# A change to a kernel

A Trainium2 kernel in raw Bass. Each change is traced through the code before it is run; then its result is given, and at the end why.

## The inputs

The reference program's inputs, by name, type and shape:

~~~text
L0_attn_x: float32 [8, 256, 128]
L0_attn_w_qkv: float32 [384, 128]
L0_attn_w_out: float32 [128, 128]
L0_ffn_w_gate_w: float32 [128, 8]
L0_ffn_w_gate_b: float32 [8]
L0_ffn_W1: float32 [8, 128, 32]
L0_ffn_b1: float32 [8, 32]
L0_ffn_W2: float32 [8, 32, 128]
L0_ffn_b2: float32 [8, 128]
L1_attn_w_kv_down: float32 [128, 128]
L1_attn_w_kv_up: float32 [128, 2048]
L1_attn_w_q: float32 [128, 1024]
L1_attn_w_out: float32 [1024, 128]
L1_ffn_w_in: float32 [512, 128]
L1_ffn_w_out: float32 [128, 256]
L1_ffn_w1: float32 [512, 128]
L1_ffn_w2: float32 [8, 128, 256]
L1_ffn_wg: float32 [2, 128]
L1_ffn_we: float32 [8, 128]
L1_ffn_gb: float32 [2]
L1_ffn_eb: float32 [8]
~~~

## The kernel

This version passes the check below. Parts that the changes do not touch are left out, as marked.

~~~python
from contextlib import ExitStack
import concourse.bass as bass
from concourse import mybir
F32 = mybir.dt.float32
F32R = mybir.dt.float32r
BF16 = mybir.dt.bfloat16
ALU = mybir.AluOpType
ACT = mybir.ActivationFunctionType
AX_X = mybir.AxisListType.X
B, S, D = 8, 256, 128
C = S // 128
NT = B * C
LH, LD = 16, 8
E = 8
SUB = 32
K_TOP = S // 2
NH, HD = 16, 64
NP = NH // 2
HID = 256
LN_EPS = 1e-5
EPS = 1e-6
KV = LH * (LD + 1) * LD
CUTS = dict(hid=1024, exp=2048)
CHUNK = sum(CUTS.values()) // NT
PARTS = (slice(0, 2), slice(2, 6), slice(6, NT))
NK = B * NP
UW = D + 1
RING = 4
EXPERT_BANKS = (4, 5, 7, 4)
KEYS_BANKS = (7, 5, 3, 5)
LATE = 5
AWAKE = 10
GATE = (slice(0, C * (B - 2)), slice(C * (B - 2), NT))
GATE_STEP = NP * (B - 2) + 4
GATE_PARTS = (4, 6, 2, 5, 6, 7)
GATE_LINKS = sum(GATE_PARTS)
def build(nc, x_in, wqkv0, wout0, wgate0, bgate0, w1_0, b1_0, w2_0, b2_0, wcut, wf_in, wgate1, bgate1, wdt_in, wraw_in,
          c_ident, c_identb, c_causal, c_maskneg, c_expand, c_rows, c_desc, out):
    with ExitStack() as ctx:
        def sb(name, shape, dt=F32):
            return ctx.enter_context(nc.sbuf_tensor(name, shape, dt))
        def sem(name):
            return ctx.enter_context(nc.semaphore(name))
        X = sb("X", [128, NT, D])
        wqkv = sb("wqkv", [128, 3 * D])
        wo0 = sb("wo0", [128, D])
        wg0 = sb("wg0", [128, E])
        bg0 = sb("bg0", [128, E])
        w1a = sb("w1a", [128, 2, 128])
        b1a = sb("b1a", [128, 2])
        w2a = sb("w2a", [128, 2, D])
        b2a = sb("b2a", [B * E, D])
        wstage = sb("wstage", [128, 2, CHUNK])
        whi, wlo = (sb(n, [128, NT * CHUNK], F32R) for n in ("whi", "wlo"))
        at, parts = 0, {}
        for name, cols in CUTS.items():
            parts[name] = (whi[:, at:at + cols], wlo[:, at:at + cols])
            at += cols
        whic, wloc = (w[:, :].rearrange("p (k c) -> p k c", k=NT) for w in (whi, wlo))
        (wh_hi, wh_lo), (we_hi, we_lo) = (parts[n] for n in ("hid", "exp"))
        wdt = sb("wdt", [128, D])
        fold = sb("fold", [128, 1 + NP])
        A_hi, A_lo, N_hi, N_lo = (sb(n, [128, NH * D], F32R) for n in ("A_hi", "A_lo", "N_hi", "N_lo"))
        kvT = sb("kvT", [128, 2, NP, D])
        made32 = sb("made32", [128, 2, 4, D])
        wf = sb("wf", [128, 2 * D])
        wg1 = sb("wg1", [128, 10])
        bg1 = sb("bg1", [128, 10])
        ident = sb("ident", [128, 128])
        identb = sb("identb", [128, 128], BF16)
        causal = sb("causal", [128, 128])
        maskneg = sb("maskneg", [128, 128], BF16)
        ones = sb("ones", [128, 128])
        expand = sb("expand", [B * E, B, 2 * 128], BF16)
        rows = sb("rows", [B * E, B])
        desc = sb("desc", [128, E])
        stats = sb("stats", [128, NT, 6])
        mv = sb("mv", [128, NT, 2])
        veps = sb("veps", [128, NT])
        rstd = sb("rstd", [128, NT])
        neghalf = sb("neghalf", [128, NT])
        rstd3 = rstd[:, :, None]
        shift = sb("shift", [128, NT])
        xn = sb("xn", [128, C, D])
        xn2 = sb("xn2", [128, C, D])
        xT = sb("xT", [128, S])
        oT = sb("oT", [128, S])
        early = sb("early", [128, 4160])
        mid = sb("mid", [128, 2 * 2 * 512])
        kv = early[:, 0:3 * KV].rearrange("p (n a) -> p n a", n=3)
        qk = early[:, 3 * KV:3 * KV + C * 2 * D].rearrange("p (c a) -> p c a", c=C)
        mul = mid[:, 0:KV]
        ex = mid[:, KV:KV + C * 2 * D].rearrange("p (c a) -> p c a", c=C)
        v9 = mid[:, KV + C * 2 * D:KV + C * 2 * D + C * (LD + 1) * LH].rearrange("p (c e h) -> p c e h", c=C, e=LD + 1)
        neg = sb("neg", [128, 2 * D])
        den0 = sb("den0", [128, LH])
        o0 = sb("o0", [128, C, D])
        gate = sb("gate", [128, NT, E])
        ga, gb_, gc, gd = (sb(f"g{i}", [128, NT, E]) for i in range(4))
        gm = sb("gm", [128, NT, 1])
        gs = sb("gs", [128, NT, 1])
        dsum = sb("dsum", [128, C * E])
        route = sb("route", [128, C, B, E])
        rank = [sb(f"rank{i}", [B * E, S]) for i in range(2)]
        top8 = sb("top8", [B * E, 8])
        selb = sb("selb", [B * E, S], BF16)
        self32 = sb("self32", [128, S])
        hs = early[:, 0:B * 2 * S].rearrange("p (b n t) -> p b n t", b=B, n=2)
        hm = mid[:, 0:4 * S].rearrange("p (r n t) -> p r n t", r=2, n=2)
        b2b = mid[:, 4 * S:4 * S + B * D].rearrange("p (b d) -> p b d", b=B)
        x2_hi, x2_lo = sb("x2_hi", [128, B, S], F32R), sb("x2_lo", [128, B, S], F32R)
        q_hi, q_lo = (sb(n, [128, RING, 2, S], F32R) for n in ("q_hi", "q_lo"))
        x1T = sb("x1T", [128, B, S])
        x1n = kvT[:, 1, 0:C, :]
        bx = x1T
        def x1n_of(b):
            return xn if b == B - 1 else x1n
        U = sb("U", [128, RING * C * 4 * UW])
        u129 = U[:, :].rearrange("p (r c h d) -> p r c h d", r=RING, c=C, h=4)
        wraw = U[:, 0:4 * NH * HD].rearrange("p (n a) -> p n a", n=4)
        wk_raw, wv_raw = wraw[:, 0, :], wraw[:, 1, :]
        wq_raw, wo_raw = (wraw[:, n, :].rearrange("p (k a) -> p k a", k=NP) for n in (2, 3))
        warm = sb("warm", [1, 1])
        pT = sb("pT", [128, 2, 3 * S])
        negm = sb("negm", [128, 2, C, 2, 32])
        rden = sb("rden", [128, 2, 2, C, 1])
        x3_hi, x3_lo = x2_hi, x2_lo
        prod = early[:, 0:2048].rearrange("p (c e d) -> p c e d", c=C, e=E)
        th = early[:, 2080:3104].rearrange("p (n t) -> p n t", n=4)
        hgs = [t.rearrange("p (n t) -> p n t", n=4) for t in (early[:, 3104:4128], U[:, 0:1024])]
        hT_hi, hT_lo = (r[:, :, :, :].rearrange("p (n a) h t -> p n (a h) t", n=2) for r in (q_hi, q_lo))
        sums = mid[:, :].rearrange("p (c a) -> p c a", c=C)
        acc4 = sums[:, :, 0:512].rearrange("p c (e d) -> p c e d", e=4)
        acc2 = sums[:, :, 512:768].rearrange("p c (e d) -> p c e d", e=2)
        acc1 = sums[:, :, 768:896]
        PS = ctx.enter_context(nc.psum_tensor("PS", [128, 8, 512], F32))
        PSf = PS[:, :, :].rearrange("p k c -> p (k c)")
        Y = PS[:, 5:7, 0:C * UW].rearrange("p h (c d) -> p h c d", c=C)
        block = ctx.enter_context(nc.Block())
        names = """ld_x0 ld_x1 ld_x2 ld_w0 ld_wa ld_w1 ld_w2 ld_st0 ld_st1 ones w_split w_hi out_done
            s1_va s1_rs s3_va s3_rs s3_res nh s1_ms s1_sn s1_xn s1_xna s1_xn1 s1_x15 s1_va15 s1_rs15 s1_xT s1_xTs s1_qkv s1_rel s1_exp s1_vs s1_phi s1_kv s1_pre s1_mul
            s1_den s1_num s1_o s1_oT s1_oTs s1_pr s1_res s1_stat s1_mv s1_rs2 s1_sh s1_x1T s1_x1s s1_lg s1_vec
            s2_vec s2_d s2_e s2_rt s2_rT s2_sb s2_sel
            s3_b2 s3_c s3_cs s3_cx s3_h s3_g s3_m s3_ms s3_hm s3_o s3_xn s3_xT s3_xs s3_hi s3_lo s3_vec
            m_fc m_fold m_kv m_kvs m_p m_32 m_hi m_lo
            a_q a_qh a_ql a_s a_max a_mT a_mc a_st a_exp a_msk a_y a_rec a_half a_yn a_u a_us
            a3_va a3_rs a3_vec a3_xn a3_xT a3_hi a3_xs a3_lo a3_lg a3_lgs
            s5g_vec s5g_d s5g_e
            f_ha f_hb f_th f_th2 f_g f_ghi f_glo f_sh f_ex f_pr f_ad f_s1 f_y f_r1 f_e""".split()
        s = {n: sem(n) for n in names}
        apart_regs = []
        def wait_apart(eng, *waits):
            values = []
            for _, value in waits:
                if not isinstance(value, int):
                    own = eng.alloc_register(f"apart{len(apart_regs)}")
                    apart_regs.append(own)
                    eng.reg_mov(own, value)
                    value = own
                values.append(value)
            eng.wait_ge(s["ld_x0"], 16)
            for (name, _), value in zip(waits, values):
                eng.wait_ge(s[name], value)
        def chain(eng, name, base=0):
            count = [0]
            def link(ins, start=None, apart=False):
                count[0] += 1
                ins.then_inc(s[name], 1)
                value = (0 if start is None else start) + base + count[0]
                if apart:
                    wait_apart(eng, (name, value))
                else:
                    eng.wait_ge(s[name], value)
            return link, count
        def pipeline(eng, stages, per, total, peel, tail, last):
            def steps(b, count=per):
                for p in range(count):
                    for lag, stage in stages:
                        k = per * b + (p - lag)
                        if isinstance(k, int) and not 0 <= k < total:
                            continue
                        stage(k, (p - lag) % per, b + (p - lag) // per)
# ... lines 183 to 190 left out
        def chunks(eng, stages):
            for p in range(NT + 10):
                for lag, stage in stages:
                    k = p - lag
                    if 0 <= k < NT:
                        stage(k, k % C, k // C)
        def sequences(eng, stages):
            pipeline(eng, stages, 2, B, 2, 0, 1)
        def short(eng, stages):
            pipeline(eng, stages, 2, B, 2, 0, 3)
        def from_(k, n):
            return not isinstance(k, int) or k >= n
        def a_steps(eng, stages, first=-2, last=NK + 12):
            for i in range(first, last):
                for stage in stages:
                    stage(i)
# ... lines 207 to 217 left out
        def upto(n, most):
            return min(n, most) if isinstance(n, int) else n
        def mm3(pe, dst, w, m, start=True, stop=True, skip=False):
            pe.matmul(dst, w[0], m[1], start=start, stop=False, skip_group_check=skip)
            pe.matmul(dst, w[1], m[0], start=False, stop=False, skip_group_check=skip)
            return pe.matmul(dst, w[0], m[0], start=False, stop=stop, skip_group_check=skip)
        LG = PS[:, 4, 3 * D:4 * D].rearrange("p (n e) -> p n e", n=NT)
# ... lines 225 to 257 left out
        def made_part(i):
            return i // 4, 4 * (i % 4 // 2), i % 2
        def made_tiles(i):
            of_n, p0, e = made_part(i)
            pair = ((A_hi, A_lo), (N_hi, N_lo))[of_n]
            return [w[:, :].rearrange("p (k e a) -> p k e a", k=NP, e=2)[:, p0:p0 + 4, e, :] for w in pair]
        @block.gpsimd
        def _(pool):
# ... lines 266 to 272 left out
            def root(stage, n, T=slice(0, C)):
                pool.wait_ge(s[stage + "_va"], n)
                pool.tensor_tensor(rstd[:, T], veps[:, T], neghalf[:, T], ALU.pow).then_inc(s[stage + "_rs"], 1)
# ... lines 276 to 287 left out
            def cut_low(k, c, b):
                pool.wait_ge(s["w_hi"], k + 1)
                pool.tensor_tensor(wloc[:, k, :], wstage[:, c, :], whic[:, k, :].bitcast(F32), ALU.subtract).then_inc(s["w_split"], 1)
# ... lines 291 to 302 left out
            def shift0(part):
                T = PARTS[part]
                pool.tensor_scalar(shift[:, T], mv[:, T, 0], -1.0, None, ALU.mult).then_inc(s["s1_ms"], 1)
                pool.wait_ge(s["s1_ms"], part)
                pool.wait_ge(s["s1_rs"], part + 1)
                pool.tensor_tensor(shift[:, T], shift[:, T], rstd[:, T], ALU.mult).then_inc(s["s1_sn"], 1)
            def last_root(k, c, b):
                if k == 1:
                    root("s1", len(PARTS), PARTS[-1])
                    shift0(len(PARTS) - 1)
# ... lines 313 to 315 left out
            def root1(k, c, b):
# ... lines 317 to 321 left out
                T = slice(k - c, k + 1)
# ... lines 323 to 330 left out
            def made_low(i):
                pool.wait_ge(s["m_32"], i + 1)
                pool.wait_ge(s["m_hi"], i + 1)
                hi, lo = made_tiles(i)
                pool.tensor_tensor(lo, made32[:, i % 2], hi.bitcast(F32), ALU.subtract).then_inc(s["m_lo"], 1)
# ... lines 336 to 348 left out
            def causal_zeros(i):
                if not 0 <= i < NK:
                    return
                pool.wait_ge(s["a_exp"], i + 1)
                for blk in (pT[:, i % 2, 0:2 * S].rearrange("k (h q) -> k h q", h=2)[:, :, 0:128],
                            pT[:, i % 2, 2 * S:3 * S].rearrange("k (h q) -> k h q", h=2)):
                    last = pool.affine_select(out=blk, in_=blk, compare_op=ALU.is_ge, fill=0.0, base=0,
                                              pattern=[[0, 2], [1, 128]], channel_multiplier=-1)
                last.then_inc(s["a_msk"], 1)
            def choose(i):
                work, b = next_slot(i)
                if work == "spread" and b >= 2:
                    pool.wait_ge(s["s3_ms"], b - 1)
                    pool.wait_ge(s["s3_g"], b + 1)
                    pool.tensor_tensor(hm[:, b % 2], hm[:, b % 2], hs[:, b], ALU.mult).then_inc(s["s3_hm"], 1)
            def low_parts(i):
                work, b = next_slot(i)
                if work == "turn":
                    pool.wait_ge(s["s3_xs"], b)
                    pool.wait_ge(s["s3_hi"], b + 1)
                    pool.tensor_tensor(x2_lo[:, b, :], xT[:], x2_hi[:, b, :].bitcast(F32), ALU.subtract).then_inc(s["s3_lo"], 1)
                if work == "turn3":
                    pool.wait_ge(s["a3_xs"], b + 1)
                    pool.wait_ge(s["a3_hi"], b + 1)
                    pool.tensor_tensor(x3_lo[:, b, :], xT[:], x3_hi[:, b, :].bitcast(F32), ALU.subtract).then_inc(s["a3_lo"], 1)
            def root3(i):
                if i % NP == 0 and 0 < i <= NK:
                    root("a3", i // NP)
                if i % NP == 2 and i // NP < B - 1:
                    root("s3", i // NP + 2, slice(C, 2 * C))
            def add_constants(i):
                b, r = i // NP, i % NP
                if r == 5 and b + 2 < B:
                    constant(b + 2)
            def constant(b):
                pool.wait_ge(s["s3_cs"], b // 2 + 1 if b < B - 1 else 4)
                pool.tensor_tensor(Xb[:, b], Xb[:, b], bx[:, b, :].rearrange("p (c d) -> p c d", c=C), ALU.add).then_inc(s["s3_cx"], 1)
# ... lines 386 to 402 left out
        def _(act):
            def turned_output(k, c, b):
                act.wait_ge(s["s1_oT"], k + 1)
                if from_(k, 2):
                    act.wait_ge(s["s1_pr"], k - 1)
                act.copy(oT[:, 128 * c:128 * c + 128], PS[:, 6, 128:256]).then_inc(s["s1_oTs"], 1)
            def turned_tokens(k, c, b):
                act.wait_ge(s["s1_xT"], k + 1)
                if from_(k, 2):
                    act.wait_ge(s["s1_qkv"], k - 1)
                act.copy(xT[:, 128 * c:128 * c + 128], PS[:, 6, 0:128]).then_inc(s["s1_xTs"], 1)
            def exponentials(k, c, b):
                act.wait_ge(s["s1_qkv"], k + 1)
                act.activation(neg[:], PS[:, 7, 0:2 * D], ACT.Relu, scale=-1.0).then_inc(s["s1_rel"], 1)
                if from_(k, 2):
                    act.wait_ge(s["s1_kv"], k - 1)
                act.copy(v9[:, c, 0:LD, :], PS[:, 7, 2 * D:3 * D].rearrange("p (h e) -> p e h", h=LH)).then_inc(s["s1_vs"], 1)
                if from_(k, 2):
                    act.wait_ge(s["s1_phi"], k - 1)
                act.wait_ge(s["s1_rel"], k + 1)
                act.activation(ex[:, c, :], neg[:], ACT.Exp, scale=-1.0).then_inc(s["s1_exp"], 1)
            def cut_high(k, c, b):
                act.wait_ge(s[f"ld_st{c}"], 16 * (b + 1))
                act.copy(whic[:, k, :], wstage[:, c, :]).then_inc(s["w_hi"], 1)
            act.wait_ge(s["ones"], 1)
            act.activation(warm[:], ones[0:1, 0:1], ACT.Exp)
            def keys_values(i):
                act.wait_ge(s["m_kv"], i + 1)
                act.activation(kvT[:, i // 2, 4 * (i % 2):4 * (i % 2) + 4, :], PS[:, KEYS_BANKS[i], :].rearrange("p (k a) -> p k a", k=4),
                               ACT.Copy, scale=1.0 if i // 2 else float(HD) ** -0.5).then_inc(s["m_kvs"], 1)
            def first_keys(k, c, b):
                if k == NT - 1:
                    turned_sequence(B - 2)
                    keys_values(0)
            def second_keys(k, c, b):
                if k == NT - 1:
                    keys_values(1)
            def apply1a(k, c, b):
                if k < 2:
                    return
                for part, T in enumerate(PARTS):
                    if k == T.start:
                        act.wait_ge(s["s1_sn"], part)
                act.wait_ge(s["s1_xT"], k - 1)
                act.activation(xn[:, c, :], X[:, k, :], ACT.Identity, bias=shift[:, k:k + 1], scale=rstd[:, k:k + 1]).then_inc(s["s1_xna"], 1)
            def apply1b(k, c, b):
                if k >= NT - 3 or c == 0:
                    return
                normalise(b, c)
            def ending(k, c, b):
                if k == NT - 1:
                    turned_sequence(B - 3)
                    normalise(B - 2, 1)
            def last_but_one(k, c, b):
                if k == NT - 2:
                    normalise(B - 1, 0)
            def normalise(b, c):
                act.wait_ge(s["s1_sh"], b + 1)
                if b >= 1:
                    act.wait_ge(s["s1_x1T"], min(b, B - 2))
                if b == B - 1:
                    act.wait_ge(s["s1_xT"], NT)
                for j in range(c + 1):
                    n = C * b + j
                    last = act.activation(x1n_of(b)[:, j, :], X[:, n, :], ACT.Identity, bias=shift[:, n:n + 1], scale=rstd[:, n:n + 1])
                last.then_inc(s["s1_xn1"], 1)
            def turned_sequence(b):
                act.wait_ge(s["s1_x1T"], b + 1)
                act.copy(x1T[:, b, :].rearrange("p (c t) -> p c t", c=C), PS[:, 1:3, 3 * D:4 * D]).then_inc(s["s1_x1s"], 1)
            def turned1(k, c, b):
                if c == 1 and b < LATE:
                    turned_sequence(b)
            def turned1_late(k, c, b):
                if k == NT - 1:
                    turned_sequence(b)
            chunks(act, ((1, turned_tokens), (5, turned_output), (0, apply1a), (9, turned1), (1, exponentials), (8, apply1b), (2, cut_high),
                         (8, turned1_late), (4, ending), (5, first_keys), (7, last_but_one), (7, second_keys)))
            def gelu(b):
                act.wait_ge(s["s3_h"], b + 1)
                for half in range(2):
                    last = act.activation(hs[:, b, half, :], PS[:, b % 2, S * half:S * half + S], ACT.Gelu, bias=b1a[:, half:half + 1])
                last.then_inc(s["s3_g"], 1)
            def made_high(i):
                act.wait_ge(s["m_p"], i + 1)
                if i >= 2:
                    act.wait_ge(s["m_lo"], i - 1)
                ps = PS[:, 7 - i % 2, :].rearrange("p (k a) -> p k a", k=4)
                act.copy(made32[:, i % 2], ps).then_inc(s["m_32"], 1)
                act.copy(made_tiles(i)[0], ps).then_inc(s["m_hi"], 1)
            act.wait_ge(s["ld_w1"], 16 * 12)
            act.wait_ge(s["s2_d"], 1)
            act.activation(gb_[:], ga[:], ACT.Exp).then_inc(s["s2_e"], 1)
            keys_values(2)
            keys_values(3)
            made_high(0)
            made_high(1)
# ... lines 499 to 504 left out
            def high_tokens(b, bank):
                act.wait_ge(s["s3_xT"], b + 1)
                act.copy(x2_hi[:, b, :], PS[:, bank, 0:S]).then_inc(s["s3_hi"], 1)
# ... lines 508 to 514 left out
            def high_queries(i):
                k = i + 2
                if not 0 <= k < NK:
                    return
                act.wait_ge(s["a_q"], k + 1)
                if k >= RING:
                    act.wait_ge(s["a_st"], k - RING + 1)
                act.copy(q_hi[:, k % RING], PS[:, 0, :].rearrange("p (h t) -> p h t", h=2)).then_inc(s["a_qh"], 1)
            def exps(i):
                if not 0 <= i < NK:
                    return
                act.wait_ge(s["a_st"], i + 1)
                if i >= 2:
                    act.wait_ge(s["a_y"], i - 1)
                act.activation(pT[:, i % 2, :], PSf[:, 3 * 512:3 * 512 + 3 * S], ACT.Exp).then_inc(s["a_exp"], 1)
# ... lines 530 to 540 left out
            def keep_values(i):
                g = i + 2
                if not 0 <= g < NK:
                    return
                act.wait_ge(s["a_u"], g + 1)
                if g // 2 >= RING:
                    act.wait_ge(s["a_y"], 2 * (g // 2 - RING) + 2)
                act.copy(u129[:, g // 2 % RING, g % 2, :, 0:D], PS[:, 7, :].rearrange("p (h d) -> p h d", h=4)).then_inc(s["a_us"], 1)
            def copied_tokens(b):
                act.wait_ge(s["s3_xT"], b + 1)
                if b >= 2:
                    act.wait_ge(s["a3_lg"], b - 1)
                    act.wait_ge(s["a3_lo"], b - 1)
                act.copy(xT[:], PS[:, 7, 0:S]).then_inc(s["s3_xs"], 1)
                act.copy(x2_hi[:, b, :], PS[:, 7, 0:S]).then_inc(s["s3_hi"], 1)
            def turned3(b):
                act.wait_ge(s["a3_xT"], b + 1)
                act.wait_ge(s["s3_lo"], min(b + 2, B))
                if b >= 1:
                    act.wait_ge(s["a3_lg"], b)
                act.copy(xT[:], PS[:, 7, 0:S]).then_inc(s["a3_xs"], 1)
                act.copy(x3_hi[:, b, :], PS[:, 7, 0:S]).then_inc(s["a3_hi"], 1)
            def logits3(b):
                act.wait_ge(s["a3_lg"], b + 1)
                lg = PS[:, 7, 0:C * 10].rearrange("p (c e) -> p c e", c=C)
                act.copy(gateb[:, b, :, :], lg[:, :, 2:10])
                act.copy(gcb[:, b, :, 0:2], lg[:, :, 0:2]).then_inc(s["a3_lgs"], 1)
# ... lines 568 to 579 left out
            def gate_exp(n, i):
                act.wait_ge(s["s5g_d"], 2 * n + i + 1)
                act.activation((gb_, gd)[i][:, GATE[n], :], ga[:, GATE[n], :], ACT.Exp).then_inc(s["s5g_e"], 1)
            def tanh(b, par):
                act.wait_ge(s["f_ha"], b + 1)
                if from_(b, 1):
                    act.wait_ge(s["f_g"], b)
                act.activation(th, PS[:, 0:2, :].rearrange("p n (m t) -> p (n m) t", m=2), ACT.Tanh, scale=0.5).then_inc(s["f_th"], 1)
            def hidden_high(b, par):
                act.wait_ge(s["f_g"], b + 1)
                if from_(b, 2):
                    act.wait_ge(s["f_sh"], b - 1)
                act.copy(hT_hi[:, par, 2:4], hgs[par][:, 2:4]).then_inc(s["f_ghi"], 1)
            def gates(i):
                if i == GATE_STEP + 1:
                    gate_exp(0, 0)
                if i == GATE_STEP + 4:
                    gate_exp(0, 1)
            def beginning(i):
                if i == NK - 1:
                    tanh(0, 0)
# ... lines 601 to 618 left out
        def _(v):
            def statistics(k):
                return v.bn_stats(stats[:, k, :], X[:, k, :])
            def moments1(part):
                T = PARTS[part]
# ... lines 624 to 633 left out
            def moments(b, link, start, stage, at=0):
                for c in range(C):
                    last = v.bn_stats(stats[:, at + c, :], Xb[:, b, c, :])
                link(last, start, apart=True)
                for c in range(C):
                    last = v.bn_aggr(mv[:, at + c, :], stats[:, at + c, :])
                link(last, start)
                v.tensor_scalar(veps[:, at:at + C], mv[:, at:at + C, 1], LN_EPS, None, ALU.add).then_inc(s[stage + "_va"], 1)
            def normalised(b, stage, n, dst=xn, first=0, at=0):
                v.wait_ge(s[stage + "_rs"], n)
                for c in range(C):
                    last = v.tensor_scalar(dst[:, c, first:], Xb[:, b, c, first:], mv[:, at + c, 0:1], rstd[:, at + c:at + c + 1],
                                           ALU.subtract, ALU.mult)
                return last
            moments1(0)
            def apply1(k, c, b):
                if k == 0:
                    v.wait_ge(s["s1_rs"], 1)
                if k < 2:
                    v.tensor_scalar(xn[:, c, :], X[:, k, :], mv[:, k, 0:1], rstd3[:, k, :],
                                    ALU.subtract, ALU.mult).then_inc(s["s1_xn"], 1)
                if k in (1, 2):
                    moments1(k)
            def features(k, c, b):
                if from_(k, 2):
                    v.wait_ge(s["s1_kv"], k - 1)
                    v.wait_ge(s["s1_mul"], k - 1)
                v.wait_ge(s["s1_exp"], k + 1)
                v.scalar_tensor_tensor(out=qk[:, c, :], in0=PS[:, 7, 0:2 * D], scalar=0.0,
                                       in1=ex[:, c, :], op0=ALU.max, op1=ALU.add).then_inc(s["s1_phi"], 1)
            def times_queries(k, c, b):
                v.wait_ge(s["s1_pre"], k + 1)
                v.tensor_tensor(mul.rearrange("p (g e a) -> p g e a", g=3, e=3),
                                PS[:, 3 * c:3 * c + 3, 0:3 * D].rearrange("p g (e a) -> p g e a", e=3),
                                qk[:, c, 0:D][:, None, None, :].broadcast_to([128, 3, 3, D]), ALU.mult).then_inc(s["s1_mul"], 1)
            def sums(k, c, b):
                v.wait_ge(s["s1_mul"], k + 1)
                v.tensor_reduce(den0[:], mul[:, D * LD:].rearrange("p (n d) -> p n d", d=LD), AX_X, ALU.add).then_inc(s["s1_den"], 1)
                v.tensor_reduce(PS[:, 3 * c, 3 * D:4 * D], mul[:, 0:D * LD].rearrange("p (n d) -> p n d", d=LD), AX_X,
                                ALU.add).then_inc(s["s1_num"], 1)
            def guard(k, c, b):
                v.wait_ge(s["s1_den"], 3 * k + 1)
                v.tensor_scalar(den0[:], den0[:], EPS, None, ALU.max).then_inc(s["s1_den"], 1)
            def attention(k, c, b):
# ... lines 678 to 683 left out
                v.tensor_tensor(o0[:, c, :].rearrange("p (h e) -> p e h", h=LH),
                                PS[:, 3 * c, 3 * D:4 * D].rearrange("p (e h) -> p e h", e=LD),
                                den0[:][:, None, :].broadcast_to([128, LD, LH]), ALU.mult).then_inc(s["s1_o"], 1)
            def residual1(k, c, b):
                v.wait_ge(s["s1_pr"], k + 1)
                v.tensor_tensor(X[:, k, :], X[:, k, :], PS[:, 6, 2 * D:3 * D], ALU.add).then_inc(s["s1_res"], 1)
            def statistics1(k, c, b):
                if k < NT - 3:
                    v.wait_ge(s["s1_res"], k + 1)
                    statistics(k).then_inc(s["s1_stat"], 1)
            def last_statistics(k, c, b):
                if k >= NT - 3:
                    v.wait_ge(s["s1_res"], k + 1)
                    statistics(k).then_inc(s["s1_stat"], 1)
                    moments_of(k)
            def aggregate1(k, c, b):
                if k < NT - 3:
                    moments_of(k)
            def moments_of(k):
                v.wait_ge(s["s1_stat"], k + 1)
                v.bn_aggr(mv[:, k, :], stats[:, k, :]).then_inc(s["s1_mv"], 1)
            def last_tokens(k, c, b):
                if k == NT - 1:
                    v.wait_ge(s["s1_mv"], NT)
                    v.tensor_scalar(veps[:, k:], mv[:, k:, 1], LN_EPS, None, ALU.add).then_inc(s["s1_va15"], 1)
                    v.wait_ge(s["s1_rs15"], 1)
                    v.wait_ge(s["s1_xT"], NT)
                    v.tensor_scalar(xn[:, c, :], X[:, k, :], mv[:, k, 0:1], rstd3[:, k, :], ALU.subtract, ALU.mult).then_inc(s["s1_x15"], 1)
# ... lines 712 to 717 left out
            def over(t):
                return t[:].broadcast_to(wideE)
# ... lines 720 to 753 left out
            def choose(b, bank):
                v.wait_ge(s["s3_g"], b + 1)
                v.wait_ge(s["s3_m"], b + 1)
                v.tensor_tensor(hm[:, b % 2], PS[:, bank, :].rearrange("p (n t) -> p n t", n=2), hs[:, b], ALU.mult).then_inc(s["s3_hm"], 1)
            def residual_s3(b, bank):
                v.wait_ge(s["s3_o"], b + 1)
                if b >= 1:
                    v.wait_ge(s["s3_cx"], b)
                v.tensor_tensor(Xb[:, b, :, :], Xb[:, b, :, :], PS[:, bank, 0:S].rearrange("p (c d) -> p c d", c=C), ALU.add).then_inc(s["s3_res"], 1)
            def moments_s3(b):
                v.wait_ge(s["s3_res"], b + 1)
                link, count = chain(v, "s3_vec")
                moments(b, link, b * 2, "s3", C)
            def apply_s3(b):
                if b >= 1:
                    v.wait_ge(s["s3_xT"], b)
                normalised(b, "s3", b + 1, xn2, 1, C).then_inc(s["s3_xn"], 1)
            def low_tokens(b, bank):
                v.wait_ge(s["s3_hi"], b + 1)
                v.tensor_tensor(x2_lo[:, b, :], PS[:, bank, 0:S], x2_hi[:, b, :].bitcast(F32), ALU.subtract).then_inc(s["s3_lo"], 1)
# ... lines 774 to 779 left out
            def low_queries(i):
                k = i + 2
                if not 0 <= k < NK:
                    return
                v.wait_ge(s["a_qh"], k + 1)
                v.tensor_tensor(q_lo[:, k % RING], PS[:, 0, :].rearrange("p (h t) -> p h t", h=2), q_hi[:, k % RING].bitcast(F32),
                                ALU.subtract).then_inc(s["a_ql"], 1)
# ... lines 787 to 814 left out
            def moments3(b):
                link, count = chain(v, "a3_vec")
                v.wait_ge(s["a_yn"], NP * (b + 1))
                moments(b, link, b * 2, "a3")
            def apply3(b):
                if b >= 1:
                    v.wait_ge(s["a3_xT"], b)
                normalised(b, "a3", b + 1).then_inc(s["a3_xn"], 1)
            def low3(b):
                v.wait_ge(s["a3_hi"], b + 1)
                v.wait_ge(s["a3_lo"], b)
                v.tensor_tensor(x3_lo[:, b, :], PS[:, 7, 0:S], x3_hi[:, b, :].bitcast(F32), ALU.subtract).then_inc(s["a3_lo"], 1)
            def slot(i):
                work, b = next_slot(i)
                if work == "outputs":
                    residual_s3(b, 7)
# ... lines 831 to 841 left out
            def hidden(b, par):
                v.wait_ge(s["f_th"], b + 1)
                v.scalar_tensor_tensor(out=th, in0=th, scalar=1.0, in1=a_ps, op0=ALU.add, op1=ALU.mult).then_inc(s["f_th2"], 1)
            def hidden_gated(b, par):
                v.wait_ge(s["f_hb"], b + 1)
                if from_(b, 2):
                    v.wait_ge(s["f_ghi"], b - 1)
                    v.wait_ge(s["f_sh"], b - 1)
                v.wait_ge(s["f_th2"], b + 1)
                v.scalar_tensor_tensor(out=hgs[par], in0=th, scalar=0.5, in1=b_ps, op0=ALU.mult, op1=ALU.mult).then_inc(s["f_g"], 1)
            def hidden_low(b, par):
                v.wait_ge(s["f_ghi"], b + 1)
                v.tensor_tensor(hT_lo[:, par, 2:4], hgs[par][:, 2:4], hT_hi[:, par, 2:4].bitcast(F32), ALU.subtract).then_inc(s["f_glo"], 1)
            def gate_part(n, part):
                T = GATE[n]
# ... lines 857 to 861 left out
                def over(a, *shape):
                    return a.broadcast_to([128, nt, *shape])
                def first_max(vals, onehot):
                    link(v.tensor_reduce(top, vals, AX_X, ALU.max))
                    link(v.tensor_tensor(less, vals, over(top, E), ALU.is_equal))
                    link(v.tensor_tensor(less, less, over(desc[:, None, :], E), ALU.mult))
                    link(v.tensor_reduce(total, less, AX_X, ALU.max))
                    link(v.tensor_tensor(onehot, less, over(total, E), ALU.is_equal))
# ... lines 870 to 903 left out
            def gates(i):
                if i == GATE_STEP:
                    v.wait_ge(s["a3_lgs"], B - 2)
                for part, step in enumerate((0, 2, 3, 5, 6, 7)):
                    if i == GATE_STEP + step:
                        gate_part(0, part)
# ... lines 910 to 918 left out
            def weigh(b, c, n):
                k = 4 * b + 2 * c + n
                if n == 0 and from_(b, 1):
                    v.wait_ge(s["f_ad"], 2 * (C * (b - 1) + c) + 2)
                v.wait_ge(s["f_ex"], k + 1)
                v.tensor_tensor(prod[:, c, 4 * n:4 * n + 4, :], PS[:, EXPERT_BANKS[2 * c + n], :].rearrange("p (m d) -> p m d", m=4),
                                gateb[:, b, c, 4 * n:4 * n + 4][:, :, None].broadcast_to([128, 4, D]), ALU.mult).then_inc(s["f_pr"], 1)
            def final(b):
                v.wait_ge(s["f_s1"], C * b + C)
                v.wait_ge(s["f_sh"], b + 1)
                v.tensor_tensor(Xb[:, b, :, :], Xb[:, b, :, :], PS[:, 6, 0:S].rearrange("p (c d) -> p c d", c=C), ALU.add).then_inc(s["f_r1"], 1)
                v.wait_ge(s["f_r1"], b + 1)
                v.tensor_tensor(Xb[:, b, :, :], Xb[:, b, :, :], acc1, ALU.add).then_inc(s["f_y"], 1)
            for b in range(B - 1):
                if b == 1:
                    low3(B - 1)
                if b == B - 2:
                    hidden(B - 1, 1)
                    hidden_gated(B - 1, 1)
                weigh(b, 0, 0)
                if b + 2 < B:
                    hidden(b + 1, 1 - b % 2)
                if b == 0:
                    apply3(B - 1)
                if b >= 1:
                    final(b - 1)
                weigh(b, 0, 1)
                if b + 2 < B:
                    hidden_gated(b + 1, 1 - b % 2)
                if b == B - 2:
                    hidden_low(B - 1, 1)
                weigh(b, 1, 0)
                if b + 2 < B:
                    hidden_low(b + 1, 1 - b % 2)
                weigh(b, 1, 1)
                for part in {1: (0,), 2: (1, 2), 3: (3, 4, 5)}.get(b, ()):
                    if part == 0:
                        v.wait_ge(s["a3_lgs"], B)
                    gate_part(1, part)
            def add_weighed(c, n):
                b = B - 1
                v.wait_ge(s["f_ex"], 4 * b + 2 * c + n + 1)
                for e in range(4):
                    if e or n:
                        v.wait_ge(s["f_e"], 4 * n + e)
                    v.scalar_tensor_tensor(out=Xb[:, b, c, :], in0=PS[:, EXPERT_BANKS[2 * c + n], D * e:D * e + D],
                                           scalar=gateb[:, b, c, 4 * n + e:4 * n + e + 1], in1=Xb[:, b, c, :],
                                           op0=ALU.mult, op1=ALU.add).then_inc(s["f_e"] if n == 0 or e < 3 else s["f_y"], 1)
            weigh(B - 1, 0, 0)
            final(B - 2)
            weigh(B - 1, 0, 1)
            v.wait_ge(s["f_sh"], B)
            v.tensor_tensor(Xb[:, B - 1], Xb[:, B - 1], PS[:, 6, 0:S].rearrange("p (c d) -> p c d", c=C), ALU.add).then_inc(s["f_r1"], 1)
            v.wait_ge(s["f_r1"], B)
            add_weighed(1, 0)
            v.wait_ge(s["f_s1"], C * (B - 1) + 1)
            v.tensor_tensor(Xb[:, B - 1, 0], Xb[:, B - 1, 0], acc1[:, 0], ALU.add).then_inc(s["f_y"], 1)
            add_weighed(1, 1)
        @block.tensor
        def _(pe):
            def transposes(bank, src, sem_name):
                for c in range(C):
                    last = pe.transpose(PS[:, bank, 128 * c:128 * c + 128], src[:, c, :], ident[:])
                last.then_inc(s[sem_name], 1)
            def turn_output(k, c, b):
                pe.wait_ge(s["s1_o"], k + 1)
                if k >= 1:
                    pe.wait_ge(s["s1_res"], k)
                if k + 3 < NT:
                    pe.wait_ge(s["s1_xTs"], k + 4)
                if k >= 1:
                    pe.wait_ge(s["s1_oTs"], k)
                pe.transpose(PS[:, 6, 128:256], o0[:, c, :], ident[:]).then_inc(s["s1_oT"], 1)
            def turn_tokens(k, c, b):
                pe.wait_ge(s["s1_xn"] if k < 2 else s["s1_xna"], k + 1 if k < 2 else k - 1)
                if k >= 1:
                    pe.wait_ge(s["s1_xTs"], k)
                if k >= 5:
                    pe.wait_ge(s["s1_oTs"], k - 4)
                    pe.wait_ge(s["s1_res"], k - 4)
                pe.transpose(PS[:, 6, 0:128], xn[:, c, :], ident[:]).then_inc(s["s1_xT"], 1)
            def project1(k, c, b):
                pe.wait_ge(s["s1_xTs"], k + 1)
                if k >= 1:
                    pe.wait_ge(s["s1_phi"], k)
                pe.matmul(PS[:, 7, 0:3 * D], xT[:, 128 * c:128 * c + 128], wqkv[:], start=True, stop=True).then_inc(s["s1_qkv"], 1)
            def project_output(k, c, b):
                pe.wait_ge(s["s1_oTs"], k + 1)
                if k + 4 < NT:
                    pe.wait_ge(s["s1_xTs"], k + 5)
                pe.matmul(PS[:, 6, 2 * D:3 * D], oT[:, 128 * c:128 * c + 128], wo0[:], start=True, stop=True).then_inc(s["s1_pr"], 1)
            def sums_of(k, c, b, g):
                w, dst = slice(3 * D * g, 3 * D * g + 3 * D), PS[:, 3 * c + g, 0:3 * D]
                if c == 0:
                    return pe.matmul(dst, causal[:], kv[:, b % 2, w], start=True, stop=True)
                return pe.matmul(dst, causal[:], kv[:, 2, w], start=False, stop=True, skip_group_check=True)
            def states(k, c, b):
                pe.wait_ge(s["s1_kv"], k + 1)
                if k == 0:
                    pe.wait_ge(s["ld_wa"], 16 * 3)
                if k >= 2:
                    pe.wait_ge(s["s1_mul"], k - 1)
                if c == 0 and k >= 8:
                    pe.wait_ge(s["s1_x1s"], k // 2 - 3)
                sums_of(k, c, b, 1)
                sums_of(k, c, b, 2)
            def states0(k, c, b):
                if k >= 2:
                    pe.wait_ge(s["s1_o"], k - 1)
                sums_of(k, c, b, 0).then_inc(s["s1_pre"], 1)
            def carry(k, c, b):
                if c == 1:
                    pe.wait_ge(s["s1_kv"], k)
                    if k >= 2:
                        pe.wait_ge(s["s1_mul"], k - 1)
                    for g in (1, 2, 0):
                        if g == 0 and k >= 2:
                            pe.wait_ge(s["s1_o"], k - 1)
                        pe.matmul(PS[:, 3 * c + g, 0:3 * D], ones[:], kv[:, b % 2, 3 * D * g:3 * D * g + 3 * D],
                                  start=True, stop=False, skip_group_check=True)
            def keep_awake(bank, count):
                for _ in range(count):
                    pe.matmul(PS[:, bank, 0:128], ones[:], ones[:], start=True, stop=True)
            def awake(k, c, b):
                if k < 2:
                    keep_awake(5, 5)
            pe.wait_ge(s["ones"], 1)
            keep_awake(5, AWAKE)
            pe.wait_ge(s["ld_w0"], 16 * 2)
            def logits1(bs):
                pe.wait_ge(s["s1_mul"], NT)
                for b in bs:
                    pe.wait_ge(s["s1_x1s"], b + 1)
                    for j in range(C):
                        last = pe.matmul(LG[:, C * b + j, :], x1T[:, b, 128 * j:128 * j + 128], wg0[:], start=True, stop=True)
                    last.then_inc(s["s1_lg"], 1)
            def turn_sequence(b):
                pe.wait_ge(s["s1_xn1"], b + 1)
                pe.wait_ge(s["s1_mul"], min(2 * b + 7, NT - 1))
                if b >= 1:
                    pe.wait_ge(s["s1_x1s"], b)
                for j in range(C):
                    if C * b + j == NT - 1:
                        pe.wait_ge(s["s1_x15"], 1)
                    last = pe.transpose(PS[:, 1 + j, 3 * D:4 * D], x1n_of(b)[:, j, :], ident[:])
                last.then_inc(s["s1_x1T"], 1)
            def turn1(k, c, b):
                if c == 1 and b < LATE:
                    turn_sequence(b)
            def turn1_late(k, c, b):
                if k == NT - 1:
                    turn_sequence(b)
                    keep_awake(0, 3)
            def keys_values(i):
                if i == 3:
                    pe.wait_ge(s["m_kvs"], 2)
                w = (wk_raw, wv_raw)[i // 2]
                for t in range(4):
                    o = 128 * (4 * (i % 2) + t)
                    last = pe.matmul(PS[:, KEYS_BANKS[i], 128 * t:128 * t + 128], w[:, o:o + 128], wdt[:], start=True, stop=True)
                last.then_inc(s["m_kv"], 1)
            def first_keys(k, c, b):
                if k == NT - 1:
                    pe.wait_ge(s["ld_w2"], 16 * 6)
                    pe.wait_ge(s["m_fold"], 5)
                    pe.wait_ge(s["s1_phi"], NT)
                    keys_values(0)
                    turn_sequence(B - 3)
                    pe.wait_ge(s["s1_mul"], NT)
                    keys_values(1)
                    logits1((0,))
                    turn_sequence(B - 2)
            def project_first(k, c, b):
                if k == NT - 1:
                    logits1((1,))
            def project_last(k, c, b):
                if k == NT - 1:
                    logits1(range(2, B - 1))
            chunks(pe, ((5, turn_output), (5, project_first), (1, turn_tokens), (3, states), (5, project_output), (3, states0), (1, project1), (9, turn1), (2, carry),
                        (1, awake), (4, first_keys), (8, turn1_late), (5, project_last)))
            def hidden0(b):
                if b >= 2:
                    pe.wait_ge(s["s3_g"], b - 1)
                for half in range(2):
                    last = pe.matmul(PS[:, b % 2, S * half:S * half + S], w1a[:, half, :], x1T[:, b, :], start=True, stop=True)
                last.then_inc(s["s3_h"], 1)
            def multiplied(i):
                pe.wait_ge(s["m_kvs"], 2 if i < 2 else 4)
                if i >= 2:
                    pe.wait_ge(s["m_hi"], i - 1)
                of_n, p0, e = made_part(i)
                h = slice(HD * e, HD * e + HD)
                for t in range(4):
                    w, m = (kvT[h, 1, p0 + t, :], wo_raw[h, p0 + t, :]) if of_n else (wq_raw[h, p0 + t, :], kvT[h, 0, p0 + t, :])
                    last = pe.matmul(PS[:, 7 - e, 128 * t:128 * t + 128], w, m, start=True, stop=True)
                last.then_inc(s["m_p"], 1)
            pe.wait_ge(s["ld_w1"], 16 * 12)
            pe.wait_ge(s["s1_oTs"], NT)
            pe.wait_ge(s["s1_res"], NT)
            logits1((B - 1,))
            pe.wait_ge(s["s1_o"], NT)
            keys_values(2)
            keys_values(3)
            multiplied(0)
            multiplied(1)
            hidden0(0)
            hidden0(1)
            for c in range(C):
                pe.wait_ge(s["s2_rt"], c + 1)
                last = pe.transpose(PS[0:B * E, 2, 128 * c:128 * c + 128], route[:, c, :, :].rearrange("p b e -> p (b e)"), ident[:])
            last.then_inc(s["s2_rT"], 1)
            keep_awake(4, 10)
            for i in range(2, 8):
                hidden0(i)
                multiplied(i)
            keep_awake(5, 12)
            pe.wait_ge(s["w_split"], NT)
            pe.wait_ge(s["s3_b2"], 2)
            pe.wait_ge(s["s2_sb"], 1)
            def spread(b, bank):
                for half in range(2):
                    last = pe.matmul(PS[:, bank, S * half:S * half + S], expand[:, b, 128 * half:128 * half + 128], selb[:], start=True, stop=True)
                last.then_inc(s["s3_m"], 1)
            def constants(b, bank, at):
                for c in range(C):
                    t = slice(128 * c, 128 * c + 128)
                    last = pe.matmul(PS[:, bank, at + 128 * c:at + 128 * c + 128], self32[:, t], b2b[:, b, :], start=(c == 0 and at == 0),
                                     stop=False, skip_group_check=True)
                return last
            def outputs0(b, bank):
                pe.wait_ge(s["s3_hm"], b + 1)
                for c in range(C):
                    t = slice(128 * c, 128 * c + 128)
                    for half in range(2):
                        last = pe.matmul(PS[:, bank, t], hm[:, b % 2, half, t], w2a[:, half, :], start=(half == 0 and b > 0), stop=(half == 1),
                                         skip_group_check=(b == 0))
                last.then_inc(s["s3_o"], 1)
            def turn_s3(b, bank):
                pe.wait_ge(s["s3_xn"], b + 1)
                transposes(bank, xn2, "s3_xT")
            spread(0, 3)
            pe.wait_ge(s["s2_sel"], 1)
            constants(0, 5, 0)
            pe.wait_ge(s["m_hi"], 8)
            spread(1, 7)
            outputs0(0, 5)
            pe.wait_ge(s["s3_g"], B)
            constants(1, 0, 0)
            for b in range(2, B - 1):
                last = constants(b, (b - 1) // 2, S * ((b - 1) % 2))
                if b % 2 == 0:
                    last.then_inc(s["s3_c"], 1)
            constants(B - 1, 6, 0).then_inc(s["s3_c"], 1)
            keep_awake(3, 4)
            turn_s3(0, 4)
            keep_awake(3, 6)
            pe.wait_ge(s["s3_lo"], 1)
            pe.wait_ge(s["m_lo"], 8)
            def project(i):
                k = i + 2
                if not 0 <= k < NK:
                    return
                b, p = k // NP, k % NP
                if k >= 1:
                    pe.wait_ge(s["a_ql"], k)
                if p == 0:
                    pe.wait_ge(s["s3_hi"], b + 1)
                    pe.wait_ge(s["s3_lo"], b + 1)
                for h in range(2):
                    w = slice(D * (2 * p + h), D * (2 * p + h) + D)
                    last = mm3(pe, PS[:, 0, S * h:S * h + S], (A_hi[:, w], A_lo[:, w]), (x2_hi[:, b, :], x2_lo[:, b, :]))
                last.then_inc(s["a_q"], 1)
            def scores(i):
                k = i + 1
                if not 0 <= k < NK:
                    return
                b, r = k // NP, k % RING
                pe.wait_ge(s["a_qh"], k + 1)
                if k >= 1:
                    pe.wait_ge(s["a_mc"], k)
                for bank, c in ((1, 1), (2, 0)):
                    keys = 128 * (c + 1)
                    for h in range(2):
                        pe.matmul(PS[:, bank, keys * h:keys * h + keys], q_hi[:, r, h, 128 * c:128 * c + 128], x2_hi[:, b, 0:keys],
                                  start=(h == 0), stop=False, skip_group_check=True)
                    last = pe.matmul(PS[:, bank, 0:2 * keys].rearrange("p (h t) -> p h t", h=2)[:, :, 128 * c:128 * c + 128], identb[:],
                                     maskneg[:, None, :].broadcast_to([128, 2, 128]), start=False, stop=True, skip_group_check=True)
                last.then_inc(s["a_s"], 1)
            def turn_max(i):
                k = i + 1
                if not 0 <= k < NK:
                    return
                pe.wait_ge(s["a_max"], k + 1)
                four = negm[:, k % 2].rearrange("p c h n -> p (c h n)")[:, 0:97]
                pe.transpose(PS[0:97, 1, 0:128], four, ident[:]).then_inc(s["a_mT"], 1)
            def scores_t(i):
                if not 0 <= i < NK:
                    return
                b, r = i // NP, i % RING
                pe.wait_ge(s["a_mc"], i + 1)
                pe.wait_ge(s["a_ql"], i + 1)
                if i >= 1:
                    pe.wait_ge(s["a_exp"], i)
                for c in range(C):
                    t = slice(128 * c, 128 * c + 128)
                    dst = PS[:, 3 + c, 0:2 * (S - 128 * c)].rearrange("p (h t) -> p h t", h=2)
                    last = mm3(pe, dst, (x2_hi[:, b, t], x2_lo[:, b, t]), (q_hi[:, r, :, 128 * c:S], q_lo[:, r, :, 128 * c:S]))
                last.then_inc(s["a_st"], 1)
            def attend(i):
                k = i - 1
                if not 0 <= k < NK:
                    return
                b, p = k // NP, k % NP
                pe.wait_ge(s["a_msk"], k + 1)
                pe.wait_ge(s["a_us"], NP * b + 2 * (p // 2) + 2)
                if k >= 1:
                    pe.wait_ge(s["a_yn"], k)
                for h in range(2):
                    for c in range(C):
                        for kt in range(c + 1):
                            o = 2 * S + 128 * h if kt else S * h + 128 * c
                            last = pe.matmul(Y[:, h, c, :], pT[:, k % 2, o:o + 128], u129[:, p // 2 % RING, kt, 2 * (p % 2) + h, :],
                                             start=(kt == 0), stop=(kt == c))
                last.then_inc(s["a_y"], 1)
            def values(i):
                g = i + 2
                if not 0 <= g < NK:
                    return
                b, c, j = g // NP, g % 2, g % NP // 2
                if g >= 1:
                    pe.wait_ge(s["a_us"], g)
                else:
                    pe.wait_ge(s["s3_hm"], 2)
                work, n = next_slot(i)
                if work == "spread" and n >= 2:
                    pe.wait_ge(s["s3_ms"], n - 1)
                for name in {"spread": (), "outputs": ("s3_res",), "turn": ("s3_hi",),
                             "turn3": ("a3_xs", "a3_hi"), "logits3": ("a3_lgs",), None: ()}[work]:
                    pe.wait_ge(s[name], n + 1)
                t, w = slice(128 * c, 128 * c + 128), slice(512 * j, 512 * j + 512)
                mm3(pe, PS[:, 7, :], (x2_hi[:, b, t], x2_lo[:, b, t]), (N_hi[:, w], N_lo[:, w])).then_inc(s["a_u"], 1)
            def turn3(b):
                pe.wait_ge(s["a3_xn"], b + 1)
                transposes(7, xn, "a3_xT")
            def logits3(b):
                pe.wait_ge(s["a3_xs"], b + 1)
                pe.wait_ge(s["a3_hi"], b + 1)
                pe.wait_ge(s["a3_lo"], b + 1)
                for c in range(C):
                    last = pe.matmul(PS[:, 7, 10 * c:10 * c + 10], xT[:, 128 * c:128 * c + 128], wg1[:], start=True, stop=True)
                last.then_inc(s["a3_lg"], 1)
# ... lines 1270 to 1296 left out
            def beginning(i):
                if i == NK - 1:
                    for name in ("a_ql", "a_mc", "a_max"):
                        pe.wait_ge(s[name], NK)
                    hidden(0, (0, 1))
# ... lines 1302 to 1315 left out
            def shared(b, par):
                if b >= 1:
                    pe.wait_ge(s["f_y"], b)
                for c in range(C):
                    t = slice(128 * c, 128 * c + 128)
                    for m in range(2):
                        last = pe.matmul(PS[:, 6, t], hgs[par][:, m, t], wf[:, 128 * m:128 * m + 128], start=(m == 0), stop=(m == 1))
                last.then_inc(s["f_sh"], 1)
# ... lines 1324 to 1353 left out
_INS = ["x", "wqkv0", "wout0", "wgate0", "bgate0", "w1_0", "b1_0", "w2_0", "b2_0", "wcut", "wf", "wgate1", "bgate1", "wdt", "wraw",
        "c_ident", "c_identb", "c_causal", "c_maskneg", "c_expand", "c_rows", "c_desc"]
def kernel(**inputs):
# ... lines 1357 to 1361 left out
    HDIM = NH * HD
# ... lines 1363 to 1393 left out
    for name in _INS:
        arr = np.ascontiguousarray(a[name])
        arrays[f"in_{name}"] = arr
        args.append(nc.dram_tensor(f"in_{name}", arr.shape, mybir.dt.from_np(arr.dtype), kind="ExternalInput").ap())
    args.append(nc.dram_tensor("out_0", (128, B, C, D), F32, kind="ExternalOutput").ap())
# ... lines 1399 to 1402 left out
~~~

## The check

Each version is built for the chip and then run in the instruction-level simulator with its race detector on. The run must end, and the outputs must be finite and agree with the reference within bounds. A version can fail by a data race, a semaphore race, a deadlock, NaN or inf, wrong values, a read of memory that it has not written, or a refusal by the build. The simulator fills memory that was never written with NaN and refuses most reads of bytes that still belong to an earlier tile.

## Change 1, to the kernel above

~~~diff
--- before.py
+++ after.py
@@ -27,7 +27,7 @@
 UW = D + 1
 RING = 4
 EXPERT_BANKS = (4, 5, 7, 4)
-KEYS_BANKS = (7, 5, 3, 5)
+KEYS_BANKS = (7, 0, 3, 5)
 LATE = 5
 AWAKE = 10
 GATE = (slice(0, C * (B - 2)), slice(C * (B - 2), NT))
@@ -1068,15 +1068,17 @@
             def turn1_late(k, c, b):
                 if k == NT - 1:
                     turn_sequence(b)
-                    keep_awake(0, 3)
-            def keys_values(i):
+                    pe.wait_ge(s["s1_o"], NT)
+                    keys_values(2, (0, 1))
+            def keys_values(i, ts=range(4)):
                 if i == 3:
                     pe.wait_ge(s["m_kvs"], 2)
                 w = (wk_raw, wv_raw)[i // 2]
-                for t in range(4):
+                for t in ts:
                     o = 128 * (4 * (i % 2) + t)
                     last = pe.matmul(PS[:, KEYS_BANKS[i], 128 * t:128 * t + 128], w[:, o:o + 128], wdt[:], start=True, stop=True)
-                last.then_inc(s["m_kv"], 1)
+                if t == 3:
+                    last.then_inc(s["m_kv"], 1)
             def first_keys(k, c, b):
                 if k == NT - 1:
                     pe.wait_ge(s["ld_w2"], 16 * 6)
@@ -1084,7 +1086,7 @@
                     pe.wait_ge(s["s1_phi"], NT)
                     keys_values(0)
                     turn_sequence(B - 3)
-                    pe.wait_ge(s["s1_mul"], NT)
+                    pe.wait_ge(s["s1_o"], NT - 1)
                     keys_values(1)
                     logits1((0,))
                     turn_sequence(B - 2)
@@ -1116,8 +1118,7 @@
             pe.wait_ge(s["s1_oTs"], NT)
             pe.wait_ge(s["s1_res"], NT)
             logits1((B - 1,))
-            pe.wait_ge(s["s1_o"], NT)
-            keys_values(2)
+            keys_values(2, (2, 3))
             keys_values(3)
             multiplied(0)
             multiplied(1)
~~~

### Trace

1. The hunks in order.
 - `KEYS_BANKS` changes from (7, 5, 3, 5) to (7, 0, 3, 5), so the i = 1 block moves from PSUM bank 5 to bank 0. PE and ACT both index this tuple.
 - `turn1_late` drops `keep_awake(0, 3)` (bank 0) and gains a wait `s1_o` >= NT followed by `keys_values(2, (0, 1))`, which writes columns 0:256 of bank 3.
 - `keys_values` takes `ts`, and increments `m_kv` only when the final t is 3.
 - `first_keys` replaces the wait `s1_mul` >= NT by `s1_o` >= NT - 1 ahead of `keys_values(1)`.
 - After the loop, the wait `s1_o` >= NT goes, and `keys_values(2)` becomes `keys_values(2, (2, 3))`.

2. Positions in PE's stream. `chunks` runs p = 0..25 with k = p - lag, NT = 16. `first_keys` (lag 4) acts at k = 15, so p = 19. `turn_output` and `project_output` (lag 5) reach k = 15 at p = 20. `turn1_late` (lag 8) reaches it at p = 23. Within one p the tuple order holds, so `turn_output` comes first.

3. Bank 0 before the new write at p = 19. Sums go to `PS[:, 3 * c + g, 0:3 * D]`, so c = 0 uses banks 0..2 and c = 1 uses banks 3..5. The last even chunk is k = 14; k = 15 never touches bank 0. On DVE, the accesses to bank 0 for k = 14 are `times_queries`, the `tensor_reduce` into `PS[:, 3 * c, 3 * D:4 * D]`, and the multiply that increments `s1_o`.
 Could the multiply's read still be running? `s1_o` >= 15 means k = 14's multiply has completed. `times_queries` for k = 14 gives `s1_mul` = 15, and `turn_sequence(B - 3)`, just ahead, waits `min(2 * 5 + 7, 15)` = 15. The reduce's result is read by that same multiply; the start of `attention` (lines 678 to 683) is left out, but `states0` also reuses bank 0 on `s1_o` alone. Every printed accessor is ordered before the write.

4. Does dropping `s1_mul` >= 16 expose something? It used to guard bank 5, which k = 15 fills with g = 2 and `times_queries` reads. Bank 5 is no longer written here. Next in line, `logits1((0,))` writes LG in bank 4, a bank DVE reads for k = 15; its first line is `pe.wait_ge(s["s1_mul"], NT)`. `turn_sequence(B - 2)` writes banks 1 and 2 in columns 3D:4D, with its own `s1_mul` wait of 15, which covers the last DVE reader of those banks. Nothing depended on the removed line alone.

5. Can the new wait stall for ever? At p = 19 `turn_output(14)` has already executed `pe.wait_ge(s["s1_o"], 15)` on the same queue. At p = 20 `turn_output(15)` executes `s1_o` >= 16, ahead of the p = 23 wait. Both added waits are already satisfied on arrival, so no new cycle arises.

6. Bank 0 after the write. ACT reads it in `second_keys` (lag 7, p = 22), after `m_kv` >= 2, and then raises `m_kvs` to 2. The next PE writer of bank 0 is `hidden0(0)`. Ahead of it stand `keys_values(3)`, with `pe.wait_ge(s["m_kvs"], 2)`, and `multiplied(0)`, with the same value. Between p = 19 and those lines, the old `keep_awake(0, 3)` would have overwritten columns 0:128 of bank 0 with no wait for ACT's copy; the diff removes exactly that call. Other keep-awake calls there use banks 5, 4 or 3 and come either before the loop, at k < 2 or later. So the copied keys survive intact.

7. Bank 3 at p = 23. Its last DVE accessor is the k = 15 multiply, which reads `PS[:, 3, 3 * D:4 * D]`. `s1_o` >= 16 covers it, while `turn_sequence(7)` in between writes only banks 1 and 2. The PSUM page of the Trainium skill says a starting matmul clears `has_written` bits over the whole bank but not data. Each 128-column block is a single matmul with `start=True`, so blocks 0 and 1 keep their values when blocks 2 and 3 start later. `logits1((B - 1,))` intervenes, but in bank 4.

8. Counts of `m_kv`: `keys_values(0)` ends at t = 3, giving 1; i = 1 gives 2; the half (0, 1) ends at t = 1 and adds nothing; the half (2, 3) gives 3; i = 3 gives 4. ACT's `m_kv` >= 3 for block 2 therefore fires after the second half. The Trainium skill's tensor-engine page states that MATMULs start and complete in program order, so that increment also covers blocks 0 and 1. `last` and `t` are bound in every call.

9. Bank 5 for i = 3: its previous contents were k = 15's g = 2, read before `s1_mul` = 16, which `logits1` waited for. No ACT read of bank 5 remains pending, since i = 1 moved away. Its own readers are covered by `m_kvs` >= 4 in `multiplied(2)`, ahead of `keep_awake(5, 12)`.

10. Operands of the earlier half. `wv_raw` and `wdt` are now read at p = 23, before PE's `ld_w1` >= 192 wait. Could `wv_raw` be loaded on `ld_w1`? PE has waited `ld_w2` >= 96 and `m_fold` >= 5 at p = 19. The load lines and `fold_out` are left out, so which semaphore carries that slice is not printed. `wk_raw` and `wdt` already rely on those two waits, and `wv_raw` sits in the same `wraw` view. No other printed PE wait names `m_fold`, so any folding of it was likely covered by that same wait in the passing version.

11. ACT's stream: `ending` at p = 19 supplies `s1_x1s` for sequence 5, `first_keys` at p = 20 needs `s1_x1T` = 7 from `turn_sequence(6)`, and `turned1_late` needs `s1_x1T` = 8, which PE issues before the new half block. None waits for a moved instruction out of turn.

12. Weighing: no printed access is left unordered and no count changes. The riskiest new access is the bank 0 write of `keys_values(1)` at p = 19. It is closed before by `s1_o` >= NT - 1 and after by `m_kvs` >= 2 in `keys_values(3)`. The remaining doubt is the unseen load of `wv_raw`. The forecast is that the version will pass.

Verdict before the run: it passes the check (chance of passing: 88 in 100).

### Result

The version passed the check. It also gave the right result on a Trainium2 chip.

## Why change 1 passed

A near version failed with a data race:

~~~text
PsumBankConflict: PSUM bank conflict (core 0): Activation READ(PS) and the earlier PE WRITE(PS) both use PSUM bank 0, partitions 0-31, and nothing orders them: the earlier instruction is PE instruction #214 and engine Activation is only synchronized with PE instructions through #204.
Prior Instruction I-4803 :  PE Matmult out=[dt.float32@PS_set+256:[[4096, 128], [1, 256]]] in=[dt.float32@x1T_set:[[2048, 128], [1, 256]], dt.float32@w1a_set+128:[[256, 128], [1, 128]]] start_tensor_calc=True stop_tensor_calc=True tile_size=(128, 128) tile_position=(0, 0)  update:S[s3_h]++1
[cut]
~~~

From that version to this one:

~~~diff
--- before.py
+++ after.py
@@ -28,5 +28,5 @@
 RING = 4
 EXPERT_BANKS = (4, 5, 7, 4)
-KEYS_BANKS = (7, 0, 3, 0)
+KEYS_BANKS = (7, 0, 3, 5)
 LATE = 5
 AWAKE = 10
~~~

The easiest place to break was the reuse of bank 0. `keys_values(1)` now puts its result there, `hidden0(0)` overwrites the same bank, and ACT reads in between. The rule comes from the message and the PSUM page: two engines must not use one bank and quadrant unordered.

Before the write, `pe.wait_ge(s["s1_o"], NT - 1)` covers chunk 14's last printed DVE read of bank 0. After it, `pe.wait_ge(s["m_kvs"], 2)` in `keys_values(3)` holds PE until ACT has copied bank 0. The removed `keep_awake(0, 3)` no longer writes there in between.

The near version also sent block 3 to bank 0. Its ACT copy raises `m_kvs` to 4, but `multiplied(0)` and `multiplied(1)` wait only for 2, and `hidden0(0)` has no wait for it. In the message, PE #214 writes `PS_set+256` from `x1T` and `w1a` and updates `s3_h`: the second half of `hidden0(0)`. Eight matmuls of `multiplied` and two of `hidden0(0)` after #204 give 214, so #204 is the last matmul of `keys_values(3)`. The ACT reader is likely its copy.

With block 3 in bank 5, the next PE writer of that bank is `keep_awake(5, 12)`. `multiplied(2)` precedes it and waits for `m_kvs` 4.

The trace in hindsight. The forecast was right. Steps 6 and 9 decide it: step 6 closes block 1 in bank 0 with `m_kvs` >= 2, and step 9 closes block 3 in bank 5 with `m_kvs` >= 4 in `multiplied(2)`. The latter wait is the order that the near version lacked ahead of `hidden0(0)`. Step 12 ranked the bank 0 write of block 1 as riskiest, and it is the bank concerned.



Steps 3 and 10 touched left-out lines: the start of `attention`, the loads and `fold_out`. The simulator pass settles the load of `wv_raw` for that run, and the chip run gave the right result.

To carry over. When a PSUM block moves to another bank, find the next writer of that bank on the PE queue and check that a wait ahead of it counts that block's own copy: here `m_kvs` 2 covers block 1, while block 3 needs 4.
